# A change to a kernel

A Trainium2 kernel in Tile. Each change is traced through the code before it is run; then its result is given, and at the end why.

## The inputs

The reference program's inputs, by name, type and shape:

~~~text
x: float32 [8, 256, 256]
ctx_768: float32 [8, 256, 192]
mask_BxS2_bk0: bool [8, 256]
L0_attn_wq: float32 [16, 256, 16]
L0_attn_bq: float32 [16, 1, 16]
L0_attn_wk: float32 [16, 256, 16]
L0_attn_bk: float32 [16, 1, 16]
L0_attn_wv: float32 [16, 256, 16]
L0_attn_bv: float32 [16, 1, 16]
L0_attn_wo: float32 [256, 256]
L0_attn_bo: float32 [256]
L0_xattn_Wq: float32 [256, 256]
L0_xattn_bq: float32 [256]
L0_xattn_Wk: float32 [192, 256]
L0_xattn_bk: float32 [256]
L0_xattn_Wv: float32 [192, 256]
L0_xattn_bv: float32 [256]
L0_ffn_gate_w: float32 [256, 8]
L0_ffn_Wg: float32 [8, 256, 512]
L0_ffn_Wu: float32 [8, 256, 512]
L0_ffn_Wd: float32 [8, 512, 256]
L1_attn_Wq: float32 [256, 256]
L1_attn_bq: float32 [256]
L1_attn_Wk: float32 [256, 256]
L1_attn_bk: float32 [256]
L1_attn_Wv: float32 [256, 256]
L1_attn_bv: float32 [256]
L1_attn_Wo: float32 [256, 256]
L1_attn_bo: float32 [256]
L1_xattn_ln_x_g: float32 [192]
L1_xattn_ln_x_b: float32 [192]
L1_xattn_ln_l_g: float32 [256]
L1_xattn_ln_l_b: float32 [256]
L1_xattn_qn_g: float32 [64]
L1_xattn_kn_g: float32 [64]
L1_xattn_Wq: float32 [256, 256]
L1_xattn_Wkv: float32 [512, 192]
L1_xattn_Wlkv: float32 [512, 256]
L1_xattn_Wo: float32 [256, 256]
L1_xattn_bo: float32 [256]
L1_ffn_Wr: float32 [256, 8]
L1_ffn_W1: float32 [8, 256, 1024]
L1_ffn_b1: float32 [8, 1024]
L1_ffn_W2: float32 [8, 1024, 256]
L1_ffn_b2: float32 [8, 256]
L2_attn_w_qkv: float32 [256, 768]
L2_attn_w_out: float32 [256, 256]
L2_xattn_Wq: float32 [256, 512]
L2_xattn_Wk: float32 [192, 512]
L2_xattn_Wv: float32 [192, 512]
L2_xattn_Wo: float32 [512, 256]
L2_xattn_bo: float32 [256]
L2_ffn_Ws1: float32 [256, 128]
L2_ffn_Ws2: float32 [128, 256]
L2_ffn_W1: float32 [8, 256, 128]
L2_ffn_W2: float32 [8, 128, 256]
L2_ffn_Wr: float32 [256, 8]
L3_attn_Wq: float32 [256, 1024]
L3_attn_Wk: float32 [256, 1024]
L3_attn_Wv: float32 [256, 1024]
L3_attn_Wo: float32 [1024, 256]
L3_attn_rel_emb: float32 [32, 16]
L3_xattn_Wq: float32 [256, 1024]
L3_xattn_Wk: float32 [192, 1024]
L3_xattn_Wv: float32 [192, 1024]
L3_xattn_Wo: float32 [1024, 256]
L3_xattn_bo: float32 [256]
L3_ffn_shared_w1: float32 [1024, 256]
L3_ffn_shared_w2: float32 [256, 1024]
L3_ffn_experts_w1: float32 [8, 1024, 256]
L3_ffn_experts_w2: float32 [8, 256, 1024]
L3_ffn_gate_w: float32 [8, 256]
~~~

## The kernel

This version passes the check below. Parts that the changes do not touch are left out, as marked.

~~~python
from contextlib import ExitStack, contextmanager
import numpy as np
import concourse.bass as bass
import concourse.tile as tile
from concourse.ap import dram_disjoint_views
from concourse import mybir
from concourse.masks import make_identity
from concourse._compat import with_exitstack
F32 = mybir.dt.float32
I32 = mybir.dt.int32
U8 = mybir.dt.uint8
AF = mybir.ActivationFunctionType
# ... lines 13 to 15 left out
P = 128
B, S, D, C = 8, 256, 256, 192
NT = S // P
# ... lines 19 to 25 left out
def decoder_kernel(ctx: ExitStack, tc: tile.TileContext, t: dict, out: bass.AP, run=range(12)):
    nc = tc.nc
    const = ctx.enter_context(tc.tile_pool(name="const", bufs=1))
    xpool = ctx.enter_context(tc.tile_pool(name="xpool", bufs=1))
    xtpool = ctx.enter_context(tc.tile_pool(name="xtpool", bufs=6))
    ring = ctx.enter_context(tc.tile_pool(name="ring", bufs=6))
    small = ctx.enter_context(tc.tile_pool(name="small", bufs=4))
    rows = ctx.enter_context(tc.tile_pool(name="rows", bufs=4))
    dram = ctx.enter_context(tc.tile_pool(name="dram", bufs=1, space=bass.MemoryType.DRAM))
    ps = ctx.enter_context(tc.tile_pool(name="ps", bufs=2, space=PSUM))
# ... lines 36 to 41 left out
    def bank(tag, name):
        tag = by_layer[1].get(tag, tag)
        pool = ps if tag in ("mm", "av") else by_layer[0]
        return pool.tile([P, 512], F32, tag=tag, name=name)
# ... lines 46 to 60 left out
    slots = dram.tile([E8 * B * S, D], F32, tag="slots", name="slots")
# ... lines 62 to 78 left out
        xb = xpool.tile([P, NT, D], F32, tag=f"x{b}", name=f"x{b}")
# ... lines 80 to 84 left out
        return ring.tile([P, 2048], F32, tag="w", name=name)
    def wload(dst, src):
        nc.sync.dma_start(out=dst, in_=src)
    def wpart(w, c0, k, cols, src):
        p = src.shape[0] // k
        v = w[:p, c0:c0 + k * cols].rearrange("p (k c) -> p k c", k=k)
        wload(v, src.rearrange("(k p) c -> p k c", p=p))
# ... lines 92 to 94 left out
    def in_order(ins):
        ins = ins.ins
        if ins.engine in chains:
            if chains[ins.engine] is not None:
# ... lines 99 to 112 left out
    def matmul(*args, **kw):
        in_order(nc.tensor.matmul(*args, **kw))
    def transpose(*args):
        in_order(nc.tensor.transpose(*args))
    def evac(dst, src):
        turn[0] += 1
        if turn[0] % 3 == 0:
            nc.scalar.copy(dst, src)
        else:
            dve.tensor_copy(dst, src)
    def leave(dst, src):
        if mybir.EngineType.DVE in chains:
            nc.scalar.copy(dst, src)
        else:
            evac(dst, src)
    def rstd_of(srcs, name):
        n = len(srcs)
        st = small.tile([P, n, 6], F32, tag="st", name=f"st_{name}")
        mv = small.tile([P, n, 2], F32, tag="mv", name=f"mv_{name}")
        for i, s in enumerate(srcs):
# ... lines 133 to 139 left out
    def transpose_x(b, name):
        p, off = b // 2, (b % 2) * S
        if b % 2 == 0:
            xT_next[p] = xtpool.tile([P, 2, 2 * S], F32, tag="xT", name=f"xT{p}_{name}")
        tr = bank("tr", f"xtr_{name}_{b}")
        for c in range(2):
            for q in range(NT):
                transpose(tr[:, c * S + q * P:c * S + (q + 1) * P],
                                    xs[b][:, q, c * P:(c + 1) * P], ident)
        dst, src = xT_next[p][:, :, off:off + S], tr.rearrange("p (c s) -> p c s", c=2)
        if name == "l4":
            for c in range(2):
                nc.scalar.activation(dst[:, c, :], src[:, c, :], AF.Copy,
                                     accum_out=sums5[:, c, b:b + 1])
        else:
            leave(dst, src)
    def norm_stats(b, y, name):
        return (b, y) + rstd_of([y[:, q, :] for q in range(NT)], f"{name}_{b}")
    def norm_scaled(of):
        b, y, mv, rs = of
        for q in range(NT):
            dve.tensor_scalar(xs[b][:, q, :], y[:, q, :], mv[:, q, 0:1], rs[:, q:q + 1],
                                    ALU.subtract, ALU.mult)
    def norm(b, y, name):
        norm_scaled(norm_stats(b, y, name))
    def finish(b, name, last):
        if last:
            nc.sync.dma_start(out=out[b].rearrange("(t p) d -> p t d", p=P), in_=xs[b])
        else:
            transpose_x(b, name)
    def norm_and_transpose(b, y, name, last):
        norm(b, y, name)
        finish(b, name, last)
    def xTb(b):
        return [xT[b // 2][:, c, (b % 2) * S:(b % 2) * S + S] for c in range(2)]
    def proj_T(w, srcs, col0, name):
        pt = bank("mm", name)
        for c in range(2):
            for k, s in enumerate(srcs):
                matmul(pt[:, c * S:(c + 1) * S],
# ... lines 180 to 188 stand in the diff
                                 start=(k == 0), stop=(k == len(srcs) - 1))
        return pt
    def exp_scores(wk, sc, segs, sums, s0, name):
        n = segs[-1][2]
        nm = small.tile([P, 2], F32, tag="nm", name=f"nm_{name}")
        if len(segs) == 2 and segs[0][2] - segs[0][1] == segs[1][2] - segs[1][1]:
            dve.tensor_reduce(nm, sc[:, :n].rearrange("p (a k) -> p a k", a=2), AX.X,
                                    ALU.max, negate=True)
        else:
            for i, (q, lo, hi) in enumerate(segs):
                dve.tensor_reduce(nm[:, i:i + 1], sc[:, lo:hi], AX.X, ALU.max, negate=True)
        ex = wk.tile([P, 512], F32, tag="ex", name=f"ex_{name}", bufs=3)
        for i, (q, lo, hi) in enumerate(segs):
            nc.scalar.activation(ex[:, lo:hi], sc[:, lo:hi], AF.Exp, bias=nm[:, i:i + 1],
                                 accum_out=sums[:, q, s0:s0 + 1])
        return ex
    def keys_first(wk, ex, n, name):
        tr = bank("tr", f"etr_{name}")
        for lo in range(0, n, P):
            transpose(tr[:, lo:lo + P], ex[:, lo:lo + P], ident)
        eT = wk.tile([P, 512], F32, tag="eT", name=f"eT_{name}", bufs=3)
        evac(eT[:, :n], tr[:, :n])
        return eT
    def softmax_av(wk, sc, segs, v, vcol, d, av, acol, sums, s0, name):
        n = segs[-1][2]
        ex = exp_scores(wk, sc, segs, sums, s0, name)
        eT = keys_first(wk, ex, n, name)
        for q, lo, hi in segs:
            nk = (hi - lo) // P
            for k in range(nk):
                matmul(av[:, q * 256 + acol:q * 256 + acol + d],
                                 eT[:, lo + k * P:lo + (k + 1) * P], v[:, k, vcol:vcol + d],
                                 start=(k == 0), stop=(k == nk - 1))
    def normalized(wk, av, sums, nh, d, name):
        rc = small.tile([P, NT, nh], F32, tag="rc", name=f"rc_{name}")
        dve.reciprocal(rc, sums)
        at = wk.tile([P, NT, 256], F32, tag="at", name=f"at_{name}", bufs=2)
# ... lines 226 to 230 left out
    def transposed(wk, at, name, aT_bufs=6):
        tr = bank("tr", f"atr_{name}")
# ... lines 233 to 237 left out
        evac(aT, tr.rearrange("p (c s) -> p c s", c=2))
        return aT
    def project_out_mm(aTs, wo, name):
        po = bank("mm", f"po_{name}")
# ... lines 242 to 247 left out
    def add_x(wk, b, po, bo, name):
        if bo is not None:
            xb = wk.tile([P, NT, D], F32, tag="xb", name=f"xb_{name}", bufs=2)
# ... lines 251 to 259 left out
    def attention16(li, kind, wq, wk_, wv, wo, tabs=None, kbias=None, bv=None, bo=None, last=False):
# ... lines 261 to 264 left out
        with tc.tile_pool(name=f"wk{li}", bufs=2) as wk:
# ... lines 266 to 280 left out
            def masked(dst, src, i):
                scale = hc[:, 4 + i % 2:5 + i % 2] if i < 2 else hc[:, i % 2:i % 2 + 1]
                if tabs is not None:
                    dve.scalar_tensor_tensor(dst, src, scale, tabs[:, i], ALU.mult, ALU.add)
                elif kbias is not None:
                    for c in range(2):
                        nc.scalar.activation(dst[:, c, :], src[:, c, :], AF.Identity, scale=scale,
                                             bias=kbias[:, 2 * i + c:2 * i + c + 1])
                elif i < 2:
                    nc.scalar.activation(dst, src, AF.Copy, scale=scale)
                else:
                    nc.scalar.activation(dst, src, AF.Identity, scale=scale, bias=hc[:, i:i + 1])
            def project_qk(b, k):
                pt = proj_T(wk_ if k else wq, xTb(b), 0, f"p{'qk'[k]}_{li}_{b}")
                return pt.rearrange("p (c s) -> p c s", c=2)
            def leave_qk(b, k, pt):
                for i in (2 * k, 2 * k + 1):
                    tg = wk.tile([P, 2, S], F32, tag=f"qk{i}", name=f"qk{i}_{li}_{b}")
                    masked(tg, pt, i)
                    qk[b, i] = tg
            def leave_v(b, pv):
                vp = vpads[b % 2]
                for e in range(2):
                    dst = vp[:, :, e::2, 16 * e:16 * e + 16]
                    pve = pv.rearrange("p (q h e) -> p q h e", q=NT, e=d)[:, :, e::2, :]
                    for q in range(NT):
                        if bv is not None:
                            dve.tensor_tensor(
                                dst[:, q], pve[:, q],
                                bv.rearrange("p (h e) -> p h e", e=d)[:, e::2, :], ALU.add)
                        else:
                            nc.scalar.copy(dst[:, q], pve[:, q])
            def project_v(b):
                leave_v(b, proj_tok(wv, xTb(b), 0, f"pv_{li}_{b}"))
            def step(i, s, first=lambda: None):
# ... lines 316 to 340 left out
                first()
# ... lines 342 to 367 left out
            def turn_maxima(i):
                b, c = blocks[i]
                tr = bank("mm", f"ntr_{li}_{b}_{c}")
# ... lines 371 to 379 left out
            def attend(i, e, whats):
                b, c = blocks[i]
                if (e, whats[0]) == (0, 0):
                    avs[i] = bank("av", f"av_{li}_{b}_{c}")
                av, vp = avs[i], vpads[b % 2]
                for what in whats:
                    for k in range(2):
                        for j in range(4):
                            h, r = 8 * c + 2 * j + e, 32 * j
                            q0 = P if causal and k == 1 else 0
                            first = e == 0 and what == 0 and k == 0
                            matmul(av[r:r + 32, what * S + q0:(what + 1) * S],
                                   vp[:, k, h, :] if what == 0 else ones[:, e, :],
                                   eTs[i, e, j // 2][:, j % 2, k * S:k * S + S - q0],
                                   start=first, stop=e == 1 and what == 1 and k == 1,
                                   skip_group_check=True)
# ... lines 396 to 406 left out
            with order_of_text(mybir.EngineType.PE, mybir.EngineType.DVE):
# ... lines 408 to 415 left out
                for i, (b, c) in enumerate(blocks):
                    more = b + 1 < B
                    if c == 0:
                        step(i, 0, lambda: normalise(i - 1, 0))
                        normalise(i - 1, 1)
                        if more:
                            pk = project_qk(b + 1, 1)
                        step(i, 1)
                        if more:
                            leave_qk(b + 1, 1, pk)
                            pq = project_qk(b + 1, 0)
                    else:
                        step(i, 0)
                        if b > 0:
                            norm_scaled(ys.pop(b - 1))
# ... lines 431 to 433 left out
                        if more:
                            pv = proj_tok(wv, xTb(b + 1), 0, f"pv_{li}_{b + 1}")
                    step(i, 2)
                    if more:
                        if c == 0:
                            leave_qk(b + 1, 0, pq)
                        else:
                            leave_v(b + 1, pv)
                    attend(i, 0, (0, 1))
                    step(i, 3)
                    if b > 0:
                        if c == 0:
                            po = project_out_mm([aTs.pop(b - 1)], wo, f"{li}_{b - 1}")
# ... lines 447 to 459 left out
                    normalise(len(blocks) - 1, half)
                norm(B - 1, project_out(wk, B - 1, [aTs.pop(B - 1)], wo, bo, f"{li}_{B - 1}"), f"l{li}")
                finish(B - 1, f"l{li}", last)
    def unit_exp(wk, st, nseg, name):
        n = 1024 // nseg
        flat = st.rearrange("p i k -> p (i k)").rearrange("p (g k) -> p g k", g=nseg)
        nm = small.tile([P, 4], F32, tag="nm", name=f"nm_{name}")
        dve.tensor_reduce(nm[:, :nseg], flat, AX.X, ALU.max, negate=True)
        ex = wk.tile([P, 1024], F32, tag="ex", name=f"ex_{name}", bufs=3)
        ex = ex.rearrange("p (g k) -> p g k", g=nseg)
        sums = small.tile([P, 4], F32, tag="us", name=f"us_{name}")
        for g in range(nseg):
            nc.scalar.activation(ex[:, g, :], flat[:, g, :], AF.Exp, bias=nm[:, g:g + 1],
                                 accum_out=sums[:, g:g + 1])
        return ex, sums, nseg, name
    def unit_scale(of):
        ex, sums, nseg, name = of
        rc = small.tile([P, 4], F32, tag="urc", name=f"urc_{name}")
        dve.reciprocal(rc[:, :nseg], sums[:, :nseg])
        nc.gpsimd.tensor_tensor(
            ex, ex, rc[:, :nseg].unsqueeze(2).to_broadcast([P, nseg, 1024 // nseg]), ALU.mult)
        return ex
    def unit_weights(wk, st, nseg, name):
        return unit_scale(unit_exp(wk, st, nseg, name))
    def unit_transposed(wk, blocks, name, eT=None):
        tr = two_banks(f"etr_{name}")
        for i, blk in enumerate(blocks):
            transpose(tr[:, i // 4, (i % 4) * P:(i % 4 + 1) * P], blk, ident)
        if eT is None:
            eT = wk.tile([P, 1024], F32, tag="eT", name=f"eT_{name}", bufs=3)
        leave(eT, tr.rearrange("p i k -> p (i k)"))
        return eT
    def attention64(li, H, wq, wkv, wo, scale, ctx=False, bo=None, rel=None, last=False, behind=None):
        d = 64
        NG = H // 4
        with tc.tile_pool(name=f"wk{li}", bufs=3) as wk, order_of_text(mybir.EngineType.PE):
            bias = rel
# ... lines 497 to 526 stand in the diff
                        r = 64 * i
                        matmul(st[:, i, q * S:(q + 1) * S], qg[r:r + d, c, q * P:(q + 1) * P],
                               kg[r:r + d, c, :], start=True, stop=True)
                if bias is not None:
                    h = 4 * g + 2 * c
                    for q in range(NT):
                        part = st[:, :, q * S:(q + 1) * S]
                        nc.vector.tensor_tensor(part, part,
                                                bias[:, h:h + 2, P * (1 - q):P * (1 - q) + S],
                                                ALU.add)
                exs[n] = unit_weights(wk, st, 4, un)
            def turn_over(n):
                ex = exs.pop(n)
                eTs[n] = unit_transposed(wk, [ex[:, 2 * i + q, k * P:(k + 1) * P] for i in range(2)
                                              for k in range(2) for q in range(NT)],
# ... lines 542 to 548 stand in the diff
                for k in range(2):
                    for i in range(2):
                        matmul(av[64 * i:64 * i + d, c * S:(c + 1) * S],
                               vg[:, k, (2 * c + i) * d:(2 * c + i + 1) * d],
                               eT[:, (2 * i + k) * S:(2 * i + k + 1) * S],
                               start=(k == 0), stop=(k == 1), skip_group_check=True)
                if c == 1:
                    aT = wk.tile([P, 2, S], F32, tag="aT", name=f"aT_{li}_{b}_{g}", bufs=5)
                    evac(aT, av.rearrange("p (c s) -> p c s", c=2))
# ... lines 558 to 567 stand in the diff
                    attend(n - 3)
                if n >= per + 3 and (n - 3) % per == 0:
                    b = (n - 3) // per - 1
                    norm(b, project_out(wk, b, aTs.pop(b), wo, bo, f"{li}_{b}"), f"l{li}")
                if n >= per + 4 and (n - 4) % per == 0:
                    b = (n - 4) // per - 1
                    finish(b, f"l{li}", last)
                    if behind is not None:
# ... lines 576 to 581 stand in the diff
        return a.unsqueeze(2).to_broadcast([P, n, E8])
    def top2(L, n, name):
        vals, hots, ids = [], [], []
        cur = L
        for i in range(2):
            v = small.tile([P, n], F32, tag=f"tv{i}", name=f"tv{i}_{name}")
            dve.tensor_reduce(v, cur, AX.X, ALU.max)
            eq = small.tile([P, n, E8], F32, tag=f"teq{i}", name=f"teq{i}_{name}")
            dve.tensor_tensor(eq, cur, bc8(v, n), ALU.is_equal)
            cand = small.tile([P, n, E8], F32, tag=f"tcd{i}", name=f"tcd{i}_{name}")
            dve.scalar_tensor_tensor(cand, eq, -8.0, iota8[:, :n, :], ALU.mult, ALU.add)
            ix = small.tile([P, n], F32, tag=f"tix{i}", name=f"tix{i}_{name}")
            dve.tensor_reduce(ix, cand, AX.X, ALU.min)
            hot = small.tile([P, n, E8], F32, tag=f"tht{i}", name=f"tht{i}_{name}")
            dve.tensor_tensor(hot, cand, bc8(ix, n), ALU.is_equal)
            vals.append(v)
            hots.append(hot)
            ids.append(ix)
            if i == 0:
                cur = small.tile([P, n, E8], F32, tag="tcur", name=f"tcur_{name}")
                dve.scalar_tensor_tensor(cur, hot, -3.0e38, L, ALU.mult, ALU.add)
        return vals, hots, ids
    def softmax2(vals, n, name):
        df = small.tile([P, n], F32, tag="s2d", name=f"s2d_{name}")
        dve.tensor_tensor(df, vals[1], vals[0], ALU.subtract)
        ee = small.tile([P, n], F32, tag="s2e", name=f"s2e_{name}")
        nc.scalar.activation(ee, df, AF.Exp)
        sm = small.tile([P, n], F32, tag="s2s", name=f"s2s_{name}")
        dve.tensor_scalar(sm, ee, 1.0, None, ALU.add)
        p1 = small.tile([P, n], F32, tag="s2p", name=f"s2p_{name}")
        dve.reciprocal(p1, sm)
        p2 = small.tile([P, n], F32, tag="s2q", name=f"s2q_{name}")
        dve.tensor_tensor(p2, ee, p1, ALU.mult)
        return p1, p2
    def token_logits(xTp, wr, name):
        pl = bank("tr", f"pl_{name}")
        for i in range(2 * NT):
            for c in range(2):
                nc.tensor.matmul(pl[:, i * E8:(i + 1) * E8], xTp[:, c, i * P:(i + 1) * P],
                                 wr[:, c, :], start=(c == 0), stop=(c == 1))
# ... lines 622 to 624 left out
    def top2_gates(p, wr, gates, name, trunc):
        n = 2 * NT
        L = token_logits(xT[p], wr, name)
        vals, hots, _ = top2(L, n, name)
# ... lines 629 to 640 left out
    def load_router(name):
        wr = const.tile([P, 2, E8], F32, tag=name, name=f"c_{name}")
        nc.sync.dma_start(out=wr, in_=t[name].rearrange("(c p) e -> p c e", p=P))
        return wr
    def add_expert(p, h, nf, w2, gates, e, name):
        for half in range(2):
            b = 2 * p + half
            py = bank("av", f"py_{name}_{half}")
# ... lines 649 to 653 left out
            if gates is None:
# ... lines 655 to 661 left out
    def hidden(p, w1, f, tag, name):
        ph = bank(tag, name)
# ... lines 664 to 667 left out
    def weights16(name, ws):
        w = wtile(name)
        return [wpart(w, 512 * i, 2, 256, src) for i, src in enumerate(ws)]
# ... lines 671 to 682 left out
        return tabs
    def l0_attn(last):
        wq, wk_, wv, wo = weights16("w0a", [t[f"L0_attn_{n}"] for n in ("wq", "wk", "wv", "wo")])
        kbias = const.tile([P, 4, 2], F32, tag="kb0", name="kb0")
        for i, n in enumerate(("bq", "bk")):
            col = load_cols(f"L0_attn_{n}", 2)
            for e in range(2):
                j = e if n == "bk" else 4 + e
                nc.gpsimd.tensor_tensor(kbias[:, 2 * i + e, :], col,
                                        hc[:, j:j + 1].to_broadcast([P, 2]), ALU.mult)
                if n == "bk":
                    nc.gpsimd.tensor_tensor(kbias[:, 2 + e, :], kbias[:, 2 + e, :],
                                            hc[:, 2 + e:3 + e].to_broadcast([P, 2]), ALU.add)
        attention16(0, "bias", wq, wk_, wv, wo, kbias=kbias.rearrange("p i c -> p (i c)"),
                    bv=load_row("L0_attn_bv", D), bo=load_row("L0_attn_bo", D), last=last)
    def clear_slots():
        routed["clear"] = True
        zero = wtile("zero")
        nc.gpsimd.memset(zero, 0.0)
        n = E8 * B * S // 16
        for i in range(16):
            nc.sync.dma_start(out=slots[i * n:(i + 1) * n].rearrange("(p r) d -> p (r d)", p=P), in_=zero)
    def l0_xattn(last):
        w = wtile("w0x")
        wq = wpart(w, 0, 2, 256, t["L0_xattn_Wq"])
        wkv = ctx_weights([w], [(0, 512), (0, 768), (0, 1024)], 256, t["L0_xattn_Wk"],
                          t["L0_xattn_Wv"])
        bq, bk = load_cols("L0_xattn_bq", 2), load_cols("L0_xattn_bk", 2)
        bqs = const.tile([P, 2], F32, tag="bqs1", name="bqs1")
        nc.gpsimd.tensor_scalar(bqs, bq, 1.0 / 16.0, None, ALU.mult)
        bv = load_row("L0_xattn_bv", D)
        clear_slots()
        with tc.tile_pool(name="wk1", bufs=3) as wk:
            for b in range(B):
                nm = f"1_{b}"
                pq = proj_T(wq, xTb(b), 0, f"pq_{nm}")
                qg = wk.tile([P, 2, S], F32, tag="qg", name=f"qg_{nm}")
# ... lines 720 to 726 stand in the diff
                                            None, ALU.add)
                vg = wk.tile([P, NT, D], F32, tag="vg", name=f"vg_{nm}")
                nc.vector.tensor_tensor(vg, pv.rearrange("p (q d) -> p q d", q=NT),
                                        bv.unsqueeze(1).to_broadcast([P, NT, D]), ALU.add)
                sc = bank("sc", f"sc_{nm}")
                for q in range(NT):
                    for c in range(2):
                        nc.tensor.matmul(sc[:, q * S:(q + 1) * S], qg[:, c, q * P:(q + 1) * P],
                                         kg[:, c, :], start=(c == 0), stop=(c == 1))
                av = bank("av", f"av_{nm}")
                sums = small.tile([P, NT, 1], F32, tag="sums", name=f"sums_{nm}")
                softmax_av(wk, sc, ALL_KEYS, vg, 0, D, av, 0, sums, 0, nm)
                rc = small.tile([P, NT, 1], F32, tag="rc", name=f"rc_{nm}")
                nc.vector.reciprocal(rc, sums)
                y = wk.tile([P, NT, D], F32, tag="y", name=f"y_{nm}", bufs=2)
                for q in range(NT):
                    nc.vector.scalar_tensor_tensor(y[:, q, :], av[:, q * D:(q + 1) * D], rc[:, q, :],
                                                   xs[b][:, q, :], ALU.mult, ALU.add)
                norm_and_transpose(b, y, "l1", last)
    def l0_ffn(last):
        NF = 4
        wr = load_router("L0_ffn_gate_w")
        with tc.tile_pool(name="wk2", bufs=2) as wk:
            gates = []
            for p in range(NB2):
                g = wk.tile([P, 2 * NT, E8], F32, tag=f"gate{p}", name=f"g2_{p}", bufs=1)
                L = token_logits(xT[p], wr, f"2_{p}")
                n = 2 * NT
                mx = small.tile([P, n], F32, tag="amx", name=f"amx_{p}")
                nc.vector.tensor_reduce(mx, L, AX.X, ALU.max)
                nc.vector.tensor_tensor(L, L, bc8(mx, n), ALU.subtract)
                ex = small.tile([P, n, E8], F32, tag="aex", name=f"aex_{p}")
                nc.scalar.activation(ex, L, AF.Exp)
                sm = small.tile([P, n], F32, tag="asm", name=f"asm_{p}")
                nc.vector.tensor_reduce(sm, ex, AX.X, ALU.add)
                rc = small.tile([P, n], F32, tag="arc", name=f"arc_{p}")
                nc.vector.reciprocal(rc, sm)
                nc.vector.tensor_tensor(g, ex, bc8(rc, n), ALU.mult)
                gates.append(g)
            for e in range(E8):
# ... lines 767 to 770 left out
                for p in range(NB2):
                    h = wk.tile([P, NF, 512], F32, tag="h", name=f"h2_{e}_{p}")
                    for f in range(NF):
                        pg = hidden(p, wg, f, "mm", f"pg_{e}_{p}_{f}")
# ... lines 775 to 782 left out
    def l1_attn(last):
        wq, wk_, wv, wo = weights16("w3a", [t[f"L1_attn_{n}"] for n in ("Wq", "Wk", "Wv", "Wo")])
        tabs = add_biases16(wtile("w3t"), "alibi", "L1_attn")
        attention16(3, "alibi", wq, wk_, wv, wo, tabs=tabs, bv=load_row("L1_attn_bv", D),
                    bo=load_row("L1_attn_bo", D), last=last)
    def l1_xattn(last):
        H, d = 4, 64
        wa, wb = wtile("w4a"), wtile("w4b")
        wq = wpart(wa, 0, 2, 256, t["L1_xattn_Wq"])
        wkv = wpart(wa, 512, 2, 512, t["L1_xattn_Wkv"])
# ... lines 793 to 799 left out
        with tc.tile_pool(name="wk4", bufs=2) as wk:
# ... lines 801 to 804 left out
            def front_stats(b):
                nm = f"4_{b}"
                cb = wk.tile([P, NT, C], F32, tag="cb", name=f"cb_{nm}")
                nc.sync.dma_start(out=cb, in_=t["ctx"][b].rearrange("(t p) d -> p t d", p=P))
                front[b] = {"stats": [
                    (src, n, name) + rstd_of([src[:, q, :] for q in range(NT)], name)
                    for src, n, name in ((xs[b], D, f"l{nm}"), (cb, C, f"c{nm}"))]}
            def front_norms(b):
                nm, zs = f"4_{b}", []
                for src, n, name, mv, rs in front[b].pop("stats"):
                    z = wk.tile([P, NT, n], F32, tag=f"z{n}", name=f"z_{name}", bufs=1)
                    for q in range(NT):
                        dve.tensor_scalar(z[:, q, :], src[:, q, :], mv[:, q, 0:1], rs[:, q:q + 1],
# ... lines 818 to 824 left out
            def front_sources(b):
                nm = f"4_{b}"
                for i, (z, w, tag) in enumerate(zip(front[b].pop("z"), (P, CK), ("lT", "cT"))):
                    tr = bank("tr", f"{tag}tr_{nm}")
# ... lines 829 to 833 left out
                    for c in range(2):
# ... lines 835 to 838 left out
                        else:
                            nc.scalar.activation(zT[:, c, :], tr[:w, c * S:(c + 1) * S],
                                                 AF.Identity, bias=o, scale=g)
                    front[b][tag] = [zT[:, c, :] for c in range(2)]
            def front_project(b):
# ... lines 844 to 847 left out
                for i, (w, s) in enumerate(((wq, f["lT"]), (wkv, f["cT"]), (wlkv, f["lT"]))):
                    pt = proj_tok(w, s, 0, f"pqk_{nm}_{i}").rearrange("p (h e) -> p h e", e=d)
                    sq = wk.tile([P, n, d], F32, tag="sq", name=f"sq_{nm}_{i}")
                    nc.scalar.activation(sq, pt, AF.Square)
                    nc.scalar.copy(raw[:, i], pt)
# ... lines 853 to 863 left out
            def front_values(b):
                nm, f = f"4_{b}", front[b]
                vg = wk.tile([P, 2 * NT, 256], F32, tag="vg4", name=f"vg_{nm}")
                for i, (w, s) in enumerate(((wkv, f.pop("cT")), (wlkv, f.pop("lT")))):
                    pv = proj_tok(w, s, 256, f"pv_{nm}_{i}")
                    nc.scalar.copy(vg[:, i * NT:(i + 1) * NT, :],
                                   pv.rearrange("p (q d) -> p q d", q=NT))
                f["v"] = vg
            def front_heads(b):
                nm, f = f"4_{b}", front[b]
                raw = f.pop("raw")
                qT = wk.tile([P, 2, S], F32, tag="qT", name=f"qT_{nm}")
                tr = bank("tr", f"qtr_{nm}")
# ... lines 877 to 880 left out
                nc.scalar.activation(qT, tr.rearrange("p (c s) -> p c s", c=2), AF.Copy, scale=gq)
                kT = wk.tile([P, 2, 2 * S], F32, tag="kT", name=f"kT_{nm}")
                for c in range(2):
                    tr = bank("tr", f"ktr_{nm}_{c}")
# ... lines 885 to 889 left out
            units = [(b, c, q) for b in range(B) for c in range(2) for q in range(NT)]
            exs, eTs, avs, aTs, ys = {}, {}, {}, {}, {}
            def scores(n):
                b, c, q = units[n]
# ... lines 894 to 902 left out
            def turn_over(n):
                b, c, q = units[n]
                ex = exs.pop(n)[0]
# ... lines 906 to 910 left out
            def attend(n):
                b, c, q = units[n]
                if q == 0:
                    return
                vg, eT = front[b]["v"], eTs.pop((b, c))
                if c == 0:
                    avs[b] = bank("av", f"av_4_{b}")
                av = avs[b]
                for k in range(4):
                    for i in range(2):
                        matmul(av[64 * i:64 * i + d, c * S:(c + 1) * S],
                               vg[:, k, (2 * c + i) * d:(2 * c + i + 1) * d],
                               eT[:, :, 4 * i + k, :],
                               start=(k == 0), stop=(k == 3), skip_group_check=True)
                if c == 1:
                    aTs[b] = wk.tile([P, 2, S], F32, tag="aT", name=f"aT_4_{b}")
                    nc.scalar.copy(aTs[b], avs.pop(b).rearrange("p (c s) -> p c s", c=2))
                    del front[b]
            with order_of_text(mybir.EngineType.PE, mybir.EngineType.DVE):
# ... lines 930 to 936 left out
                for n in range(len(units) + 5):
                    b, j = n // 4, n % 4
                    if n < len(units):
                        scores(n)
                    if j == 0 and b - 2 in ys:
                        norm_scaled(ys.pop(b - 2))
                    if b + 1 < B:
                        (front_sources, front_project, front_values, front_heads)[j](b + 1)
                    if b + 2 < B:
                        if j == 2:
                            front_stats(b + 2)
                        elif j == 3:
                            front_norms(b + 2)
                    if n < len(units):
                        unit_scale(exs[n])
                    if 0 <= n - 2 < len(units):
                        turn_over(n - 2)
                    if 0 <= n - 3 < len(units):
                        attend(n - 3)
                    if j == 3 and b > 0:
                        y = project_out(wk, b - 1, [aTs.pop(b - 1)], wo, bo, f"4_{b - 1}")
# ... lines 958 to 965 left out
    def choose(b0, b1):
        n = b1 - b0
        if not chosen:
            chosen["wr"] = load_router("L1_ffn_Wr")
# ... lines 970 to 973 left out
        pl = bank("tr", f"pl_5_{b0}")
        for c in range(2):
            part = small.tile([P, n, E8], F32, tag="pr5", name=f"pr_5_{b0}_{c}")
            nc.gpsimd.tensor_tensor(part, sums5[:, c, b0:b1].unsqueeze(2).to_broadcast([P, n, E8]),
                                    chosen["wr"][:, c:c + 1, :].to_broadcast([P, n, E8]), ALU.mult)
# ... lines 979 to 982 left out
        vals, _, ids = top2(L, n, f"5_{b0}")
# ... lines 984 to 988 left out
    def fetch(j):
        got = []
        for n in ("w1", "w2", "b"):
# ... lines 992 to 996 left out
            got.append(w)
        chosen["w", j] = got
    def l1_ffn(last):
# ... lines 1000 to 1007 left out
        with tc.tile_pool(name="wk5", bufs=2) as wk, order_of_text(mybir.EngineType.PE):
            hs = {}
            def rise(j):
# ... lines 1011 to 1013 left out
                srcs = xTb(j // 2)
                for g in range(NF // 2):
                    ph = bank("mm" if g % 2 else "sc", f"ph_5_{j}_{g}")
                    for i in range(2):
                        f = 2 * g + i
                        for c in range(2):
                            matmul(ph[:, i * S:(i + 1) * S], w1[:, c, f * P:(f + 1) * P], srcs[c],
# ... lines 1021 to 1025 left out
            def fall(j):
                b, k, h = j // 2, j % 2, hs.pop(j)
                _, w2, bs = chosen.pop(("w", j))
                w2, b2 = w2.rearrange("p (f d) -> p f d", f=NF), bs[:, :D]
                py = bank("av", f"py_5_{j}")
# ... lines 1031 to 1039 left out
            for j in range(2 * B):
# ... lines 1041 to 1047 left out
                elif j == 1:
# ... lines 1049 to 1055 left out
    def l2_attn(last):
        wq, wk_, wv, wo = weights16("w6a", [t[f"L2_attn_{n}"] for n in ("wq", "wk", "wv", "w_out")])
        attention16(6, "causal", wq, wk_, wv, wo, last=last)
    def l2_xattn(last):
        wa, wb = wtile("w7a"), wtile("w7b")
        wq = wpart(wa, 0, 2, 512, t["L2_xattn_Wq"])
        wkv = ctx_weights([wa, wb], [(0, 1024), (0, 1536), (1, 0)], 512, t["L2_xattn_Wk"],
# ... lines 1063 to 1065 left out
        attention64(7, 8, wq, wkv, wo, 0.125, ctx=True, bo=load_row("L2_xattn_bo", D), last=last)
    def l2_ffn(last):
        wr = load_router("L2_ffn_Wr")
        tiles = [wtile("w8a"), wtile("w8b"), wtile("w8c")]
        w1s, w2s = [], []
        for e in range(E8 + 1):
            w, c0 = tiles[e // 4], (e % 4) * 512
            w1s.append(wpart(w, c0, 2, P, t["L2_ffn_Ws1"] if e == 0 else t["L2_ffn_W1"][e - 1]))
            w2s.append(wpart(w, c0 + 256, 1, D, t["L2_ffn_Ws2"] if e == 0 else t["L2_ffn_W2"][e - 1]))
        with tc.tile_pool(name="wk8", bufs=3) as wk:
            for p in range(NB2):
                gates = wk.tile([P, 2 * NT, E8], F32, tag="gate", name=f"g8_{p}")
                top2_gates(p, wr, gates, f"8_{p}", True)
                for e in range(E8 + 1):
                    ph = hidden(p, w1s[e], 0, "mm" if e % 2 else "sc", f"ph8_{p}_{e}")
# ... lines 1081 to 1087 left out
    def relative_bias():
        W = S + P
        w = wtile("w9r")
        hot, emb, line = w[:32, 0:512], w[:32, 512:528], w[:16, 1024:1536]
        wload(hot, t["buckets"])
        wload(emb, t["L3_attn_rel_emb"])
        pb = bank("mm", "pb9")
# ... lines 1095 to 1099 left out
        for g in range(4):
            src = lines[4 * g:4 * g + 4]
            win = bass.AP(src.tensor, src.offset + P - 1, [[511, P], [512 * P, 4], [1, W]])
            nc.sync.dma_start(out=bias[:, 4 * g:4 * g + 4, :], in_=win)
        rel9.append(bias)
    def l3_attn(last):
        ws = [wtile(f"w9{c}") for c in "abcd"]
        wq = wpart(ws[0], 0, 2, 1024, t["L3_attn_Wq"])
# ... lines 1108 to 1112 left out
        attention64(9, 16, wq, (wk_, wv), wo, 1.0, rel=rel9[0], last=last)
    def l3_xattn(last):
        ws = [wtile(f"w10{c}") for c in "abcd"]
        wq = wpart(ws[0], 0, 2, 1024, t["L3_xattn_Wq"])
        wkv = ctx_weights(ws, [(1, 0), (2, 0), (1, 1024)], 1024, t["L3_xattn_Wk"], t["L3_xattn_Wv"])
        wo = wpart(ws[3], 0, 8, 256, t["L3_xattn_Wo"])
        route_setup()
        attention64(10, 16, wq, wkv, wo, 0.125, ctx=True, bo=load_row("L3_xattn_bo", D), last=last,
                    behind=lambda b: route_pair(b // 2, xT_next[b // 2]) if b % 2 and not last else [])
    before = allones = k256 = e2048 = tile_no = place_no = None
    def route_setup():
# ... lines 1124 to 1126 left out
        before = keep([P, P], "before")
# ... lines 1128 to 1145 left out
        routed["wr"] = load_router("L3_ffn_gate_w")
# ... lines 1147 to 1153 left out
    def route_pair(p, xTp):
        scatters = []
        r, n, nm = routed, 2 * NT, f"11_{p}"
        part = slice(n * p, n * (p + 1))
        L = token_logits(xTp, r["wr"], nm)
        vals, hots, _ = top2(L, n, nm)
        both = small.tile([P, n, E8], F32, tag="both", name=f"both_{nm}")
        nc.vector.tensor_tensor(both, hots[0], hots[1], ALU.add)
        bank_ = bank("tr", f"rank_{nm}")
# ... lines 1163 to 1190 left out
    def route_tiles():
# ... lines 1192 to 1195 left out
        tiles = keep([P, E8], "tiles")
        nc.vector.tensor_reduce(tiles, over, AX.X, ALU.add)
# ... lines 1198 to 1200 left out
        nc.vector.tensor_copy(ends[0][:, 8:], tiles)
# ... lines 1202 to 1210 left out
        of = keep(full, "of")
# ... lines 1212 to 1228 left out
        first = of_tile(base, "first")
        nc.vector.scalar_tensor_tensor(first, no, 256.0, first, ALU.mult, ALU.add)
# ... lines 1231 to 1235 left out
        nc.vector.tensor_tensor(xrow, first.unsqueeze(2).to_broadcast(both),
# ... lines 1237 to 1253 left out
    def l3_ffn(last):
        NF = 8
        if "pool" not in routed:
            routed["pool"] = ctx.enter_context(tc.tile_pool(name="route", bufs=1))
# ... lines 1258 to 1263 left out
        with tc.tile_pool(name="wk11", bufs=2) as wk:
# ... lines 1265 to 1279 left out
            def perceptron(srcs, w, name):
# ... lines 1281 to 1283 left out
                for g in range(NF // 2):
                    ph = bank("mm" if g % 2 else "sc", f"ph11_{name}_{g}")
                    for i in range(2):
                        for c in range(2):
                            f = 2 * g + i
                            nc.tensor.matmul(ph[:, i * S:(i + 1) * S], w1[:, c, f * P:(f + 1) * P],
                                             srcs[c], start=(c == 0), stop=(c == 1))
                    nc.scalar.activation(h[:, 2 * g:2 * g + 2, :].rearrange("p a s -> p (a s)"), ph,
                                         AF.Silu)
                py = bank("av", f"py11_{name}")
# ... lines 1294 to 1306 left out
            def turn_tile(j):
                xg = placed[j]
                tr = bank("tr", f"xgtr_{j}")
# ... lines 1310 to 1316 left out
            mixed, got = {}, {}
# ... lines 1318 to 1320 left out
            def shared(b):
                py = perceptron(xTb(b), w, f"s{b}")
                src = mixed.get(b, xs[b])
                nc.vector.tensor_tensor(mixed.get(b) or mix_tile(b), py, src, ALU.add)
            def gather(b, k, q):
                if q == 0:
                    got[b, k] = wk.tile([P, NT, D], F32, tag=f"got{k}", name=f"got{k}_{b}", bufs=3)
                i = b * NT + q
                nc.gpsimd.indirect_dma_start(
                    out=got[b, k][:, q, :], out_offset=None, in_=given,
                    in_offset=bass.IndirectOffsetOnAxis(ap=where[k][:, i:i + 1], axis=0))
            def combine(b):
                src = mixed.get(b, xs[b])
                if b not in mixed:
                    mix_tile(b)
                for k in range(2):
                    for q in range(NT):
                        i = b * NT + q
                        nc.vector.scalar_tensor_tensor(mixed[b][:, q, :], got[b, k][:, q, :],
                                                       share[k][:, i:i + 1], src[:, q, :],
                                                       ALU.mult, ALU.add)
                    src = mixed[b]
# ... lines 1343 to 1350 left out
            for j in range(NTILES):
                if j + 2 < NTILES:
                    load_tile(j + 2)
                    fetch_weights(j + 2)
                elif j + 2 == NTILES:
                    w = shared_weights("s1")
                if j + 1 < NTILES:
                    turn_tile(j + 1)
                py = perceptron(placed.pop(j), fetched.pop(j), str(j))
                yo = wk.tile([P, NT, D], F32, tag="yo", name=f"yo_{j}")
                nc.vector.tensor_copy(yo, py)
                nc.sync.dma_start(out=given[j * 256:(j + 1) * 256].rearrange("(q p) d -> p q d", p=P), in_=yo)
            todo = [(b, k, q) for b in range(B) for k in range(2) for q in range(NT)]
            for b in range(FIRST, B + 1):
                if b < B:
                    n = -(-len(todo) // max(B - 1 - b, 1))
                    for item in todo[:n]:
                        gather(*item)
                        if item[1:] == (1, NT - 1):
                            combine(item[0])
                            if item[0] < b:
                                norm_and_transpose(item[0], mixed[item[0]], "l11", last)
                    todo = todo[n:]
                    ahead = b in mixed
                    shared(b)
                    if ahead:
                        norm_and_transpose(b, mixed[b], "l11", last)
                    else:
                        pace = small.tile([P, 1], F32, tag="pace", name=f"pace_{b}")
                        nc.gpsimd.tensor_copy(pace, mixed[b][:, 0, 0:1])
    ctxT = const.tile([P, 2, B * S], F32, tag="ctxT", name="ctxT")
    def ctxTb(b):
        return [ctxT[:, c, b * S:(b + 1) * S] for c in range(2)]
    def project_ctx(ws, b, col0, name):
        wkm, wvm, wr = ws
        main, rem = ctxTb(b)
        pk, pv = bank("mm", f"pk_{name}"), bank("mm", f"pv_{name}")
        for c in range(2):
            matmul(pk[:, c * S:(c + 1) * S], wkm[:, col0 + c * P:col0 + (c + 1) * P], main,
                   start=(c == 0), stop=False, skip_group_check=True)
# ... lines 1391 to 1402 stand in the diff
                                       ((0, wk_[P:C]), (64, wv[P:C])))):
            for r, src in parts:
                wload(w[tl][r:r + src.shape[0], c:c + n], src)
            got.append(w[tl][:, c:c + n])
        return got
    with banks():
        for b in range(B):
            transpose_x(b, "in")
    nc.sync.dma_start(out=ctxT[:, 0, :], in_=t["ctxT"][0:P])
    for i in range(2):
        nc.sync.dma_start(out=ctxT[64 * i:64 * i + 64, 1, :], in_=t["ctxT"][P:C])
    layers = [l0_attn, l0_xattn, l0_ffn, l1_attn, l1_xattn, l1_ffn,
              l2_attn, l2_xattn, l2_ffn, l3_attn, l3_xattn, l3_ffn]
    biases = ExitStack()
    pool9, rel9 = [], []
    for i in run:
        xT[:] = xT_next
        if i == 10:
            routed["pool"] = ctx.enter_context(tc.tile_pool(name="route", bufs=1))
        if i in (7, 9) and not pool9:
            pool9.append(biases.enter_context(tc.tile_pool(name="bias", bufs=1)))
        with banks(**({"tr": "mm", "sc": "mm"} if i in (0, 3, 4, 6, 7, 9, 10) else {})):
            layers[i](i == run[-1])
        if i == 9:
            biases.close()
def _cols(v, n):
    return np.ascontiguousarray(v.reshape(n, P).T)
def _strips():
    z = np.zeros((4, 32, 6), np.float32)
    z[:, :16, 0] = z[:, 16:, 1] = 1.0
    z[:, 17, 2] = z[:, 1, 3] = 1.0
    z[:, :, 4:] = 0.25 * z[:, :, :2]
    return z.reshape(P, 6)
def _tables():
    slopes = (1.0 / 2.0 ** (np.arange(16, dtype=np.float32) / np.float32(16))).astype(np.float32)
    pos = np.arange(S, dtype=np.float32)
    tab = np.zeros((P, 4, 2, S), np.float32)
    for h in range(16):
# ... lines 1441 to 1463 left out
def _arrays(i):
# ... lines 1465 to 1467 left out
    a["ctx"] = f["ctx_768"]
# ... lines 1469 to 1472 left out
    for n in ("wq", "wk", "wv"):
# ... lines 1474 to 1500 left out
    for i, n in enumerate(("wq", "wk", "wv")):
# ... lines 1502 to 1533 left out
~~~

## The check

Each version is built for the chip and then run in the instruction-level simulator with its race detector on. The run must end, and the outputs must be finite and agree with the reference within bounds. A version can fail by a data race, a semaphore race, a deadlock, NaN or inf, wrong values, a read of memory that it has not written, or a refusal by the build. The simulator fills memory that was never written with NaN and refuses most reads of bytes that still belong to an earlier tile. Tile gives a tile its slot at its first write; tiles of one tag take their slots in the order in which the code first writes them, while other ready work may be reordered; a deadlock over slots is found when the kernel is built.

## Change 1, to the kernel above

~~~diff
--- before.py
+++ after.py
@@ -180,9 +180,10 @@
                                  w[:, k, col0 + c * P:col0 + (c + 1) * P], s,
                                  start=(k == 0), stop=(k == len(srcs) - 1))
         return pt
-    def proj_tok(w, srcs, col0, name):
-        pt = bank("mm", name)
-        for q in range(NT):
+    def proj_tok(w, srcs, col0, name, tiles=range(NT), pt=None):
+        if pt is None:
+            pt = bank("mm", name)
+        for q in tiles:
             for k, s in enumerate(srcs):
                 matmul(pt[:, q * 256:(q + 1) * 256], s[:, q * P:(q + 1) * P],
                                  w[:, k, col0:col0 + 256],
@@ -497,30 +498,40 @@
             def project(b, g):
                 src = xTb(b)
                 gn = f"{li}_{b}_{g}"
-                pq = proj_T(wq, src, g * 256, f"pq_{gn}")
-                qg = wk.tile([P, 2, S], F32, tag="qg", name=f"qg_{gn}")
-                nc.scalar.activation(qg, pq.rearrange("p (c s) -> p c s", c=2), AF.Copy,
-                                     scale=scale)
-                if ctx:
-                    pk, pv = project_ctx(wkv, b, g * 256, gn)
-                else:
-                    pk = proj_T(wkv[0], src, g * 256, f"pk_{gn}")
-                    pv = None
-                kg = wk.tile([P, 2, S], F32, tag="kg", name=f"kg_{gn}")
-                nc.vector.tensor_copy(kg, pk.rearrange("p (c s) -> p c s", c=2))
-                if pv is None:
-                    pv = proj_tok(wkv[1], src, g * 256, f"pv_{gn}")
-                vg = wk.tile([P, NT, 256], F32, tag="vg", name=f"vg_{gn}")
-                evac(vg, pv.rearrange("p (q d) -> p q d", q=NT))
-                return qg, kg, vg
+                got = groups[b, g] = {}
+                def leave_kv(pk, pv):
+                    kg = got["k"] = wk.tile([P, 2, S], F32, tag="kg", name=f"kg_{gn}")
+                    nc.vector.tensor_copy(kg, pk.rearrange("p (c s) -> p c s", c=2))
+                    if pv is not None:
+                        leave_v(pv)
+                def leave_v(pv):
+                    vg = got["v"] = wk.tile([P, NT, 256], F32, tag="vg", name=f"vg_{gn}")
+                    evac(vg, pv.rearrange("p (q d) -> p q d", q=NT))
+                def first():
+                    if ctx:
+                        got["p"] = project_ctx(wkv, b, g * 256, gn)
+                    else:
+                        leave_kv(proj_T(wkv[0], src, g * 256, f"pk_{gn}"), None)
+                        got["p"] = proj_tok(wkv[1], src, g * 256, f"pv_{gn}", range(1))
+                def second():
+                    if ctx:
+                        pk, pv, rest = got.pop("p")
+                        rest()
+                        leave_kv(pk, pv)
+                def third():
+                    if not ctx:
+                        leave_v(proj_tok(wkv[1], src, g * 256, "", range(1, NT), got.pop("p")))
+                    pq = proj_T(wq, src, g * 256, f"pq_{gn}")
+                    qg = got["q"] = wk.tile([P, 2, S], F32, tag="qg", name=f"qg_{gn}")
+                    nc.scalar.activation(qg, pq.rearrange("p (c s) -> p c s", c=2), AF.Copy,
+                                         scale=scale)
+                return first, second, third
             units = [(b, g, c) for b in range(B) for g in range(NG) for c in range(2)]
             groups, exs, eTs, avs, aTs = {}, {}, {}, {}, {}
             def scores(n):
                 b, g, c = units[n]
                 un = f"{li}_{b}_{g}_{c}"
-                if c == 1 and n + 1 < len(units):
-                    groups[units[n + 1][:2]] = project(*units[n + 1][:2])
-                qg, kg, _ = groups[b, g]
+                qg, kg = groups[b, g]["q"], groups[b, g]["k"]
                 st = two_banks(f"s_{un}")
                 for q in range(NT):
                     for i in range(2):
@@ -542,7 +553,7 @@
                                          "_".join(map(str, (li,) + units[n])))
             def attend(n):
                 b, g, c = units[n]
-                vg = groups[b, g][2]
+                vg = groups[b, g]["v"]
                 if c == 0:
                     avs[b, g] = bank("av", f"av_{li}_{b}_{g}")
                 av, eT = avs[b, g], eTs.pop(n)
@@ -558,10 +569,19 @@
                     aTs.setdefault(b, []).append(aT)
             per = 2 * NG
             later = []
-            groups[units[0][:2]] = project(*units[0][:2])
+            for f in project(*units[0][:2]):
+                f()
+            parts = None
             for n in range(len(units) + 5):
+                c = n % 2
+                if c == 0:
+                    parts = project(*units[n + 2][:2]) if n + 2 < len(units) else None
+                elif parts:
+                    parts[1]()
                 if n < len(units):
                     scores(n)
+                if c == 1 and parts:
+                    parts[2]()
                 if 0 <= n - 2 < len(units):
                     turn_over(n - 2)
                 if 0 <= n - 3 < len(units):
@@ -576,6 +596,8 @@
                         later += behind(b)
                 if later:
                     later.pop(0)()
+                if c == 0 and parts:
+                    parts[0]()
             for f in later:
                 f()
     def bc8(a, n):
@@ -720,7 +742,8 @@
                 for c in range(2):
                     nc.scalar.activation(qg[:, c, :], pq[:, c * S:(c + 1) * S], AF.Identity,
                                          bias=bqs[:, c:c + 1], scale=1.0 / 16.0)
-                pk, pv = project_ctx(wkv, b, 0, nm)
+                pk, pv, rest = project_ctx(wkv, b, 0, nm)
+                rest()
                 kg = wk.tile([P, 2, S], F32, tag="kg", name=f"kg_{nm}")
                 for c in range(2):
                     nc.vector.tensor_scalar(kg[:, c, :], pk[:, c * S:(c + 1) * S], bk[:, c:c + 1],
@@ -1391,12 +1414,13 @@
         for q in range(NT):
             matmul(pv[:, q * 256:(q + 1) * 256], main[:, q * P:(q + 1) * P],
                    wvm[:, col0:col0 + 256], start=(q == 0), stop=False, skip_group_check=True)
-        for i in range(2):
-            matmul(pk[:, i * S:(i + 1) * S], wr[0:64, col0 + i * P:col0 + (i + 1) * P], rem[0:64, :],
-                   start=False, stop=(i == 1), skip_group_check=True)
-            matmul(pv[:, i * 256:(i + 1) * 256], rem[64:P, i * P:(i + 1) * P],
-                   wr[64:P, col0:col0 + 256], start=False, stop=(i == 1), skip_group_check=True)
-        return pk, pv
+        def rest():
+            for i in range(2):
+                matmul(pk[:, i * S:(i + 1) * S], wr[0:64, col0 + i * P:col0 + (i + 1) * P],
+                       rem[0:64, :], start=False, stop=(i == 1), skip_group_check=True)
+                matmul(pv[:, i * 256:(i + 1) * 256], rem[64:P, i * P:(i + 1) * P],
+                       wr[64:P, col0:col0 + 256], start=False, stop=(i == 1), skip_group_check=True)
+        return pk, pv, rest
     def ctx_weights(w, c0, n, wk_, wv):
         got = []
         for (tl, c), parts in zip(c0, (((0, wk_[0:P]),), ((0, wv[0:P]),),
~~~

### Trace

1. The hunks, in order.
- `proj_tok` gains `tiles` and `pt`, so one "mm" PSUM tile can be filled by two calls.
- `project` in `attention64` returns `first`, `second`, `third`. It touches tags "mm", "qg", "kg", "vg" and the dict `groups`, and the q projection moves last.
- `scores` and `attend` read `groups[b, g]["q"]`, `["k"]`, `["v"]`.
- The main loop calls `parts[1]` before `scores` and `parts[2]` after it on odd n, and `parts[0]` at the end of even n.
- `l0_xattn` unpacks three values and calls `rest()` at once.
- `project_ctx` defers its four K=64 matmuls into `rest`.

2. Pools and order. `ps` has `bufs=2`, so "mm" has two slots and "av" two, four banks in all. For layers 7, 9 and 10, `banks(**{"tr": "mm", "sc": "mm"})` sends `bank("tr")` and `bank("sc")` to "mm" as well. The body of `two_banks` is left out; it may use the `by_layer[0]` pool or `ps`. `order_of_text(mybir.EngineType.PE)` chains the `matmul` and `transpose` helpers in text order. An "mm" tile that is open, meaning written while its reader depends on later TensorE text, therefore holds its slot against every allocation in between.

3. Python state. At n=0, `project(*units[2][:2])` creates `groups[0,1] = {}`. `first` runs at the end of n=0, `second` and `third` at n=1. `scores(2)` reads "q" and "k", both set by then: "k" in `first` or `second`, "q" in `third`. `attend(2)` at n=5 reads "v". Layer 7 has NG=2 and 32 units. At n=28, `units[30]` is the last group. At n=30, `n + 2 < len(units)` fails, `parts` is None, and n=31 skips both calls. Every key exists before its read.

4. Context layers (7, 10), the "mm" window. Does an allocation fall between `first` and `second`? `first` writes pk and pv, taking both slots, as the last statement of the even trip. The next trip has c=1 and begins with `parts[1]()`: `rest()`, then `leave_kv` copies pk with `nc.vector.tensor_copy` and pv through `evac`. No TensorE text lies between the two. The TensorE sequence for pk and pv is contiguous, as before. Both slots free once the copies run, and these depend on nothing later than `rest`. Then `scores(n)` and `pq` in `third` follow.

5. Tiles still open when `first` starts. In layer 7, per=4 and `project_out` runs at n=7, 11, …; `finish` runs at n=8, 12, … In layer 10, per=8 and they run at n=11, 19, … and n=12, 20, … `finish` calls `transpose_x`, whose `tr` is an "mm" tile released by `leave`. `later.pop(0)()` and `behind(b)` stand before `parts[0]()` in the text. `token_logits` uses plain `nc.tensor.matmul` into `bank("tr")`, outside the chain. Its tile `pl` shares the tag, and tiles of one tag are first written in code order, so `pl` and `rank_` get slots before pk. Their readers are VectorE work independent of pk. The later `rank_` lines are left out. On the printed lines no cycle forms.

6. Layer 9 (`ctx` false), the "mm" window. `first` writes pk in slot A, and the copy to `kg` frees it. It then writes pv in slot B, columns 0:256 only (`range(1)`). pv stays open through `second`, which does nothing here, and through `scores(n)`, until `third` writes columns 256:512 and `leave_v` evacuates it. The only allocation inside the window is `st = two_banks(...)`. If `st` were an "mm" tile, it needs one slot as a single tile indexed `st[:, i, ...]`. Slot A comes free after the `kg` copy, which needs a "kg" slot (step 8). If `st` lives in the other pool, there is no contention. In `third`, pv's remaining matmuls precede `pq`, so `pq` waits at most on `leave_v` or on the Exp reads of `st`, both of which depend on earlier text.

7. Written-bits for the split pv. q=0: `start=(k == 0)` clears bank B's bits, then k=1 accumulates and the group closes. In `third`, q=1 with k=0 clears the bits again. The Trainium skill page "PSUM — Partial Sum Buffer" states that this clears bits over the bank, not data, so columns 0:256 keep their finished sums. The score matmuls in between write `st`, a live tile in other banks. For the context case, pk and pv use `start` only on their first matmul, and `rest` accumulates with `start=False`. No `start=True` hits those banks in between, by step 4. `evac(vg, ...)` reads all 512 columns after both halves are written. In the prologue `first`, `second`, `third` run back to back, with `got.pop("p")` supplying the tile.

8. SBUF slots, `wk` with `bufs=3`. Number groups G=0,1,…; group G is scored at n=2G, 2G+1 and attended at n=2G+3, 2G+4.
- `vg` of G is written at n=2G−1 in both variants, before `attend(n-3)` in the text. Its slot was last used by G−3, whose final read is at n=2G−2. That is earlier text, so three slots suffice with none to spare.
- `kg` of G is written at the end of n=2G−2 (layer 9) or the start of 2G−1. G−3 was last read at n=2G−5.
- `qg` of G is written at 2G−1 after `scores`, with the same margin.
For G=3: `vg` is written at n=5, and `attend(1)` of group 0 ran at n=4.

9. Row tiles. `rest` alternates K=64 matmuls from partitions 0:64 into pk and from 64:128 into pv, which are separate tiles in separate banks. In context layers the old text was pq, main, rest, copies, scores; the new text still has rest directly before `scores`. Those score matmuls write `st[:, i, ...]`, one bank per row half. In layer 9 the neighbours of `scores` are full-array projection matmuls into other banks. No pair of row tiles newly shares a bank.

10. Sources. `src = xTb(b)` is taken at `project` time from `xT`, fixed for the layer by `xT[:] = xT_next`. `first` reads the next batch's `xT` at most one trip earlier, which only shortens lifetimes in `xtpool` (six slots). `l0_xattn` emits the same instruction sequence as before. The empty name `""` passed to `proj_tok` is unused since `pt` is given. No new engine or memory operand appears, and the tags and shapes are unchanged.

11. Weighing. No race, unwritten read or value fault follows from the printed lines. The riskiest new access is the half-written pv held in an "mm" slot across `scores(n)` in layer 9. It is closed by `leave_v(proj_tok(..., range(1, NT), got.pop("p")))` standing before `pq` in `third`, with at most one allocation in the window. A slot deadlock through the unprinted `two_banks` or routing lines is the remaining possibility. The forecast is a pass.

Verdict before the run: it passes the check (chance of passing: 85 in 100).

### Result

The version passed the check. It also gave the right result on a Trainium2 chip.

## Why change 1 passed

A near version deadlocked:

~~~text
DeadlockException: Deadlock detected!
Tile xb_7_3_13690 (needed by I-13691, InstTensorTensor from kernel.py::252) is waiting for a slot of tag 'xb' of pool 'wk7' (bufs=2); all of that tag's slots are held by xb_7_1_13283, xb_7_2_13486.
Tile xtr_l7_0_13135 (needed by I-13136, InstMatmult from kernel.py::116) is waiting for a slot of tag 'mm' of pool 'ps' (bufs=2); all of that tag's slots are held by pk_7_2_1_13128, pv_7_2_1_13129.
Tile w9b_15369 (needed by I-15373, InstDMACopy from kernel.py::87) is waiting for a slot of tag 'w' of pool 'ring' (bufs=6); all of that tag's slots are held by w7a_12718, w7b_12719, w8a_14379, w8b_14380, w8c_14381, w9a_15368.
[cut]
~~~

From that version to this one:

~~~diff
--- before.py
+++ after.py
@@ -587,6 +587,4 @@
                 if 0 <= n - 3 < len(units):
                     attend(n - 3)
-                if c == 0 and parts:
-                    parts[0]()
                 if n >= per + 3 and (n - 3) % per == 0:
                     b = (n - 3) // per - 1
@@ -599,4 +597,6 @@
                 if later:
                     later.pop(0)()
+                if c == 0 and parts:
+                    parts[0]()
             for f in later:
                 f()
~~~

The weak place is tag "mm" of `ps`, which has `bufs=2`. In layers 7 and 10, `first` calls `project_ctx`, which writes both pk and pv, so both slots are taken. They come back only after `rest()` and the copies in `leave_kv`, which `second` issues at the start of the next trip. The deciding rule comes from the code: `order_of_text(mybir.EngineType.PE)` keeps the chained matmuls and transposes in text order, so in these layers no chained instruction may first write another "mm" tile between `first` and `second`.

The passing version meets this by placing `if c == 0 and parts: parts[0]()` last in the trip, with `parts[1]()` first in the next.

The near version called `parts[0]()` ahead of `finish`. In layer 7, per is 4. At n=8, `units[10]` is (2, 1, 0), so `first` wrote `pk_7_2_1_13128` and `pv_7_2_1_13129`. On the same trip `(n - 4) % per == 0` gives b=0, and `transpose_x` asked for `xtr_l7_0_13135`, since "tr" maps to "mm". The message shows it waiting on exactly those two tiles. Their release needs `rest()`, which is chained behind the waiting transpose I-13136. The "xb" and "w" waits are likely consequences. Tile found the cycle while building, so no program existed. The passing version also gave the right result on the chip.

The trace in hindsight. The pass was forecast for the right cause. Steps 4 and 5 decided it: `first` is "the last statement of the even trip", and `finish` at n=8 takes its "mm" tile earlier in the text. Two claims are wrong. Step 10 says the earlier read in `first` "only shortens lifetimes in `xtpool`": the last read of `src` is `pq` in `third`, still on the odd trip and now after `scores`, so no lifetime shortens, and in layers 7 and 10 `first` reads `ctxT`, not `xT`. Step 9 says the neighbours of `scores` in layer 9 are projection matmuls: on even trips the transposes of `turn_over` follow it.

Steps 2 and 6 rested on the left-out `two_banks`, step 5 on the left-out `rank_` lines. The pass settles both slot doubts, because a slot deadlock is found at build. Step 11 ranked the layer 9 split pv as riskiest; the near version deadlocked instead in layer 7, where pk and pv hold both slots. Whether layer 9 tolerates the earlier placement is not shown, since the printed deadlock lies in layer 7.

To carry over. When a change splits a PSUM accumulation into parts issued at different points of a loop with TensorE held to text order, list every tile of the same tag, aliased tags included, that is first written between the parts. Those whose first write the closing part is held behind must fit, as many as are live at once, in the slots that the open tiles leave free.
